# A change to a kernel

A Trainium2 kernel in raw Bass. Each change is traced through the code before it is run; then its result is given, and at the end why.

## The kernel

This version passes the check below. Parts that the changes do not touch are left out, as marked.

~~~python
import numpy as np
import concourse.bass as bass
from concourse import mybir
from contextlib import ExitStack
F32 = mybir.dt.float32
I32 = mybir.dt.int32
U32 = mybir.dt.uint32
ALU = mybir.AluOpType
ACT = mybir.ActivationFunctionType
AX = mybir.AxisListType
P = 128
B, T, D = 8, 512, 128
NC_ = T // P
NT = B * NC_
# ... lines 15 to 18 left out
PAIRS = B // 2
LN_EPS = 1e-5
CE, CH, CAP = 64, 64, 256
ROUTE_SCALE = 2.5
# ... lines 23 to 29 left out
    def sb(self, name, shape, dtype=F32):
        return self.enter_context(self.nc.sbuf_tensor(name, shape, dtype))
# ... lines 32 to 35 left out
class Signal:
    def __init__(self, ctx, nc, name, per=0):
        self.sem = ctx.semaphore(name)
        self.per = per
    def at(self, i, k):
        return i * self.per + k
# ... lines 42 to 65 left out
        self.ctx, self.nc, self.dram = ctx, nc, dram
        self.h_more = self.sb("h", [P, NT + 2 * NC_, D])
        self.h = self.h_more[:, 0:NT, :]
        self.bank = [ctx.enter_context(nc.psum_tensor(f"bank{n}", [P, T], F32)) for n in range(8)]
        self.w = {}
        self.loaded = {}
        self.load_log = []
    def sb(self, name, shape, dtype=F32):
        return self.ctx.enter_context(self.nc.sbuf_tensor(name, shape, dtype))
    def load(self, layer, name):
        src = self.dram[name]
        self.load_log.append(name)
        t = layer.enter_context(self.nc.sbuf_tensor(f"w_{name}_{len(self.load_log)}", list(src.shape), src.dtype))
        s = layer.semaphore(f"loaded_{name}_{len(self.load_log)}")
        self.w[name] = t
        self.loaded[name] = s
        return t, s, src
# ... lines 83 to 89 left out
    ids = m.sb("ids", [P, NT], I32)
# ... lines 91 to 93 left out
        def _(sp):
            for _, t, s, src in loads + rest:
                sp.dma_start(t[:, :], src).then_inc(s, 16)
            sp.wait_ge(gathered[B - 1].sem, 16 * NC_)
            sp.dma_start(m.queues[0:CE * CAP, :].rearrange("(n p r) d -> p n (r d)", p=P, r=4),
                         m.zeros[:, :].rearrange("p (o x) -> p o x", o=1).broadcast_to([P, CE * CAP // T, T])).then_inc(m.queues_zero, 16)
        @block.gpsimd
        def _(pool):
            pool.dma_start(ids[:, :], m.dram["ids"]).then_inc(ids_in.sem, 16)
            pool.wait_ge(ids_in.sem, 16)
            for n in range(NT):
                pool.indirect_dma_start(
                    out=rows[:, n, :], out_offset=None, in_=m.dram["table"],
                    in_offset=bass.IndirectOffsetOnAxis(ap=ids[:, n:n + 1].bitcast(U32), axis=0),
                ).then_inc(gathered[n // NC_].sem, 16)
# ... lines 109 to 122 left out
                nc.tensor.matmul(out[:, :, :], w["ident"][:, :], g[:, :, D:2 * D], start=False, stop=False)
# ... lines 124 to 127 left out
        def _(dve):
            for b in range(B):
                dve.wait_ge(summed.sem, b + 1)
                nc.vector.tensor_copy(m.h[:, b * NC_:(b + 1) * NC_, :],
                                      m.bank[b % 4][:, :].rearrange("p (c d) -> p c d", c=NC_)).then_inc(copied.sem, 1)
# ... lines 133 to 135 left out
    def __init__(self, ctx, nc, m, tag, slots=(0, 1), tiles=NC_):
        self.nc, self.m, self.tiles = nc, m, tiles
        self.slots = slots
# ... lines 139 to 141 left out
        self.root = Signal(ctx, nc, tag + "_norm_root", n)
        self.ready = Signal(ctx, nc, tag + "_norm_ready", n)
    def vector_stats(self, dve, i, src):
        nc, m = self.nc, self.m
        for k, s in enumerate(self.slots):
            for c in range(self.tiles):
                last = nc.vector.bn_stats(m.nstat[s][:, c, :], part(src[k], c))
            last.then_inc(self.step.sem, 1)
# ... lines 150 to 160 left out
    def vector_scale(self, dve, i, src, out):
        nc, m = self.nc, self.m
        for k, s in enumerate(self.slots):
            dve.wait_ge(self.root.sem, self.root.at(i, k + 1))
            for c in range(self.tiles):
                last = nc.vector.tensor_scalar(out[k][:, c, :], part(src[k], c), m.nmv[s][:, c, 0:1],
                                               m.nrstd[s][:, c:c + 1], ALU.subtract, ALU.mult)
            last.then_inc(self.ready.sem, 1)
    def pair(self, i):
        return [self.m.h_more[:, bass.ds((2 * i + s) * NC_, NC_), :] for s in range(2)]
    def vector(self, dve, i, src, out):
        self.vector_stats(dve, i, src)
        self.vector_aggr(dve, i)
        self.vector_scale(dve, i, src, out)
    def gpsimd(self, pool, i):
        for k, s in enumerate(self.slots):
            pool.wait_ge(self.var.sem, self.var.at(i, k + 1))
            self.nc.gpsimd.tensor_tensor(self.m.nrstd[s][:, 0:self.tiles], self.m.nrstd[s][:, 0:self.tiles], self.m.minus_half[:, 0:self.tiles],
                                         ALU.pow).then_inc(self.root.sem, 1)
def linear_attention(ctx, nc, m):
    S = range(2)
    sig = lambda name, per: Signal(ctx, nc, "la_" + name, per)
    norm = Norm(ctx, nc, m, "la")
    xt_ps, xt_sb = sig("xt_ps", 2), sig("xt_sb", 2)
# ... lines 185 to 190 left out
    sc_ps, a_sb = sig("sc_ps", 16), sig("a_sb", 16)
    av_ps, ot_sb = sig("av_ps", 8), sig("ot_sb", 8)
    y_ps, h_sb = sig("y_ps", 2), sig("h_sb", 2)
    NS = NC_ - 1
    XN, XT = m.XN, m.XT
    QT, KT, EX = m.t512a, m.t512b, m.t512c
    KM, A, V, KTOK, ST, OT = m.KM, m.A, m.V, m.KTOK, m.ST, m.OT
# ... lines 198 to 218 left out
                    nc.vector.tensor_tensor_scan(EX[s][:, 0, :], w["ones"][:, :], KT[s][:, :], 0.0, ALU.mult, ALU.add).then_inc(z_step.sem, 1)
# ... lines 220 to 252 left out
        def _(pool):
            norm.gpsimd(pool, 0)
            with pool.Fori(0, PAIRS) as i:
                norm.gpsimd(pool, i + 1)
# ... lines 257 to 291 left out
                        last = nc.tensor.transpose(m.bank[4 * s][:, c * P:(c + 1) * P], XN[s][:, c, :], w["ident"][:, :])
# ... lines 293 to 307 left out
                        last = nc.tensor.transpose(m.bank[4 * s + 1][:, c * P:(c + 1) * P], KT[s][:, c * P:(c + 1) * P], w["ident"][:, :])
# ... lines 309 to 368 left out
    S = range(2)
    sig = lambda name, per: Signal(ctx, nc, "mf_" + name, per)
# ... lines 371 to 373 left out
    late = [(n, *m.load(ctx, n)) for n in ("gfc1", "gfc1_b", "gfc2_rep", "gfc2_b", "task_b1", "b1", "ln_coef", "ln_rows",
                                            "task_b2", "gate_row", "gate_pad")]
# ... lines 376 to 389 left out
    norm, norm2 = Norm(ctx, nc, m, "mf"), Norm(ctx, nc, m, "mf2")
    xt_ps, xt_sb, gh_ps, gh_sb = sig("xt_ps", 2), sig("xt_sb", 2), sig("gh_ps", 2), sig("gh_sb", 2)
    gate_ps, gate_sb, small_ps, small_sb = sig("gate_ps", 0), sig("gate_sb", 0), sig("small_ps", 0), sig("small_sb", 0)
    gs_sb, xn_kept = sig("gs_sb", 2), sig("xn_kept", 32)
    XN = m.XN
    m1_ps, m1_sb, m2_ps, m2_sb = sig("m1_ps", 2), sig("m1_sb", 2), sig("m2_ps", 2), sig("m2_sb", 2)
    f_ps, f_sb, o_ps, r_sb, sc_sb, hb_sb, h_sb = (sig("f_ps", 8), sig("f_sb", 8), sig("o_ps", 2), sig("r_sb", 2), sig("sc_sb", 2),
                                                  sig("hb_sb", 2), sig("h_sb", 2))
    over = lambda v, n=NC_: v.rearrange("p (o t) -> p o t", o=1).broadcast_to([P, n, v.shape[-1]])
    with nc.Block() as block:
        @block.sync
        def _(sp):
            for _, t, sem, src in late:
                sp.dma_start(t[:, :], src).then_inc(sem, 16)
            sp.dma_start(W1, m.dram["W1"]).then_inc(w1_in, 16)
            sp.dma_start(W2, m.dram["W2"]).then_inc(w2_in, 16)
            with sp.Fori(0, PAIRS) as i:
                for s in S:
                    sp.wait_ge(norm.ready.sem, norm.ready.at(i, s + 1))
                    sp.dma_start(m.XNA[:, bass.ds((2 * i + s) * NC_, NC_), :], XN[s][:, :, :]).then_inc(xn_kept.sem, 16)
# ... lines 410 to 436 left out
                    nc.vector.tensor_scalar(gb2[s][:, :], w["ones"][:, 0:P], grow[:, bass.ds(2 * i + s, 1)], w["gate_row"][:, 1:2],
                                            ALU.mult, ALU.add).then_inc(gs_sb.sem, 1)
# ... lines 439 to 467 left out
        def _(pool):
            norm.gpsimd(pool, 0)
            with pool.Fori(0, PAIRS) as i:
                norm.gpsimd(pool, i + 1)
            pool.wait_ge(small_sb.sem, 2)
            with pool.Fori(0, PAIRS) as i:
                for s in S:
                    hs = m.h[:, bass.ds((2 * i + s) * NC_, NC_), :]
                    nc.gpsimd.tensor_tensor(hs, hs, over(lngb[:, D:2 * D]), ALU.add).then_inc(hb_sb.sem, 1)
                norm2.gpsimd(pool, i)
# ... lines 478 to 504 left out
                        last = nc.tensor.transpose(m.bank[4 * s][:, c * P:(c + 1) * P], XN[s][:, c, :], w["ident"][:, :])
# ... lines 506 to 551 left out
def retention(ctx, nc, m):
    S = range(2)
    sig = lambda name, per: Signal(ctx, nc, "re_" + name, per)
    w = m.w
    late = [(n, *m.load(ctx, n)) for n in ("r_wvt", "center", "r_wq", "r_wk", "r_wg", "r_wo", "gn", "decay_q0", "decay_q1", "decay_k")]
    XN, XT, KT, KTOK = m.XN, m.XT, m.t512b, m.KTOK
    G, TH = [m.t512c[s][:, 0, :] for s in S], [m.t512c[s][:, 1, :] for s in S]
    A = [m.big[:, s * 8 * T:(s + 1) * 8 * T].rearrange("p (u c a t) -> p u c a t", u=8, c=2, a=2) for s in S]
    VP = [[m.big[:, (16 + 2 * s + par) * T:(17 + 2 * s + par) * T].rearrange("p (c n) -> p c n", c=NC_) for par in range(2)] for s in S]
    V = [m.big[:, (20 + s) * T:(21 + s) * T].rearrange("p (c n) -> p c n", c=NC_) for s in S]
    Y, SQ = [m.big[:, (22 + s) * T:(23 + s) * T] for s in S], [m.ST[s][:, 1, :] for s in S]
    ST = [m.ST[s][:, 0, :] for s in S]
# ... lines 564 to 568 left out
    norm = Norm(ctx, nc, m, "re")
    wv_ps, wv_sb, zeroed = sig("wv_ps", 0), sig("wv_sb", 0), sig("zeroed", 0)
    xt_ps, xt_sb, q_ps, q_sb, k_ps, k_sb = sig("xt_ps", 2), sig("xt_sb", 2), sig("q_ps", 2), sig("q_sb", 2), sig("k_ps", 2), sig("k_sb", 2)
    g_ps, g_sb, v_ps, v_sb, kt_ps, kt_sb = sig("g_ps", 2), sig("g_sb", 2), sig("v_ps", 2), sig("v_sb", 2), sig("kt_ps", 2), sig("kt_sb", 2)
    st_ps, st_sb, sc_ps, a_sb, av_ps = sig("st_ps", 6), sig("st_sb", 6), sig("sc_ps", 8), sig("a_sb", 16), sig("av_ps", 2)
    sq_sb, y_sb, var_ps, var_sb, root, rstd, wide_ps = (sig("sq_sb", 2), sig("y_sb", 2), sig("var_ps", 2), sig("var_sb", 2), sig("root", 1),
                                                        sig("rstd", 1), sig("wide_ps", 2))
    spread = sig("spread", 2)
    gn_sb, sum_sb, th_sb, z_sb, y_ps, h_sb = sig("gn_sb", 2), sig("sum_sb", 2), sig("th_sb", 2), sig("z_sb", 2), sig("y_ps", 2), sig("h_sb", 2)
    NS = NC_ - 1
    QB, KB, TB, OB = m.bank[0:2], m.bank[2:4], m.bank[6:8], m.bank[4:6]
# ... lines 580 to 584 left out
        def _(sp):
            for _, t, sem, src in late:
                sp.dma_start(t[:, :], src).then_inc(sem, 16)
        @block.gpsimd
        def _(pool):
            for s in S:
                for par in range(2):
                    nc.gpsimd.memset(VP[s][par][:, :, :], 0.0).then_inc(zeroed.sem, 1)
            pool.wait_ge(zeroed.sem, 4)
            for i in range(PAIRS):
                norm.gpsimd(pool, i)
# ... lines 596 to 709 left out
                        last = nc.tensor.transpose(TB[s][:, c * P:(c + 1) * P], XN[s][:, c, :], w["ident"][:, :])
# ... lines 711 to 725 left out
                        last = nc.tensor.transpose(KB[s][:, c * P:(c + 1) * P], KT[s][:, c * P:(c + 1) * P], w["ident"][:, :])
# ... lines 727 to 785 left out
                        last = nc.tensor.matmul(OB[s][:, c * P:(c + 1) * P], SQ[s][:, c * P:(c + 1) * P], w["ident"][:, :], start=True, stop=True)
# ... lines 787 to 817 left out
def balanced_experts(ctx, nc, m):
    S = range(2)
    E, M, ITERS = 8, T // 8, 8
    BE = B * E
    sig = lambda name, per: Signal(ctx, nc, "be_" + name, per)
    w = m.w
    late = [(n, *m.load(ctx, n)) for n in ("gate_w", "experts", "later_expert")]
    XN, XT, XTA = m.XN, m.XT, m.XTA
    G = m.big[:, 0:NC_ * BE]
# ... lines 827 to 838 left out
    norm = Norm(ctx, nc, m, "be")
    xt_ps, xt_sb, xt_kept, lg_ps, lg_sb = sig("xt_ps", 2), sig("xt_sb", 2), sig("xt_kept", 32), sig("lg_ps", 2), sig("lg_sb", 2)
# ... lines 841 to 846 left out
    y_ps, yw_sb, yr_sb, h_sb = sig("y_ps", 8), sig("yw_sb", 8), sig("yr_sb", 8), sig("h_sb", 2)
    with nc.Block() as block:
# ... lines 849 to 866 left out
        def _(dve):
# ... lines 868 to 880 left out
            nc.vector.tensor_copy(colsum[:, :], m.w["ones"][:, 0:BE]).then_inc(lg_sb.sem, 1)
# ... lines 882 to 897 left out
            def link(ins):
                chain[0] += 1
                ins.then_inc(pick.sem, 1)
                dve.wait_ge(pick.sem, chain[0])
# ... lines 902 to 915 left out
            link(nc.vector.tensor_tensor_scan(PRE[0:BE, :], w["ones"][0:BE, :], EQ[0:BE, :], 0.0, ALU.mult, ALU.add))
# ... lines 917 to 925 left out
            with dve.Fori(0, PAIRS) as i:
                hs = [m.h[:, bass.ds((2 * i + s) * NC_, NC_), :] for s in S]
# ... lines 928 to 947 left out
        def _(pool):
            norm.gpsimd(pool, 0)
            with pool.Fori(0, PAIRS) as i:
                norm.gpsimd(pool, i + 1)
# ... lines 952 to 1016 left out
class Top2:
# ... lines 1018 to 1027 left out
    def vector(self, dve, i, values):
        nc, E, rows = self.nc, self.E, self.rows
        over = lambda v: v.rearrange("p (n o) -> p n o", o=1).broadcast_to([P, rows, E])
        n = [0]
        def link(ins):
            n[0] += 1
            ins.then_inc(self.step.sem, 1)
            dve.wait_ge(self.step.sem, self.step.at(i, n[0]))
# ... lines 1036 to 1045 left out
def attention_and_experts(ctx, nc, m):
    S = range(2)
    U, GQ, CG = 64, 64, 4
# ... lines 1049 to 1053 left out
    late = [(n, *m.load(ctx, n)) for n in ("a_wx", "a_wt", "a_bt", "a_wa", "a_ba", "router", "ramp")]
    XN, XT = m.XN, m.XT
# ... lines 1056 to 1061 left out
    EX = [m.t512a[g] for g in range(2)]
# ... lines 1063 to 1066 left out
    xt_ps, xt_sb, kq_ps, kq_sb, xa_kept = sig("xt_ps", 2), sig("xt_sb", 2), sig("kq_ps", 2), sig("kq_sb", 2), sig("xa_kept", 32)
# ... lines 1068 to 1071 left out
    E, H = 8, 256
    HB = H // P
    UNITS = [(e, s) for e in range(E) for s in S]
    NU = len(UNITS)
# ... lines 1076 to 1087 left out
    TH = lambda u: m.ST[0][:, u // 2 % 2, half(u)]
# ... lines 1089 to 1093 left out
    top = Top2(ctx, nc, m, "rf", 2, E)
    x_ps, x_sb, lg_ps, lg_sb = sig("xt_ps", 1), sig("xt_sb", 1), sig("lg_ps", 1), sig("lg_sb", 1)
    wstep, e2_in, e2_sb, w_sb = sig("wstep", 4), sig("e2_in", 1), sig("e2_sb", 1), sig("w_sb", 1)
    gu_ps, th_sb, a1_sb, ac_sb = sig("gu_ps", NU), sig("th_sb", NU), sig("a1_sb", NU), sig("ac_sb", NU)
    at_ps, at_sb, dn, y_ps, h_sb = sig("at_ps", NU // 2), sig("at_sb", NU // 2), sig("dn", NU // 2), sig("y_ps", 1), sig("h_sb", 1)
    zeroed = sig("zeroed", 0)
    GU = lambda u: m.bank[3 + u % 3]
    TR, OUT = m.bank[6], m.bank[7][:, 0:2 * D]
# ... lines 1102 to 1109 left out
    COUNT = PAIRS * NC_
# ... lines 1111 to 1114 left out
    with nc.Block() as block:
        @block.sync
        def _(sp):
            for _, t, sem, src in late:
                sp.dma_start(t[:, :], src).then_inc(sem, 16)
            sp.wait_ge(ones_in.sem, 1)
            with sp.Fori(0, PAIRS) as i:
                for s in S:
                    sp.wait_ge(norm.ready.sem, norm.ready.at(i, s + 1))
                    sp.dma_start(XA[:, bass.ds((2 * i + s) * NC_, NC_), 0:D], XN[s][:, :, :]).then_inc(xa_kept.sem, 16)
            sp.dma_start(wgu[:, :, :].rearrange("p e n -> p (e n)"), m.dram["wgu"]).then_inc(wgu_in, 16)
            sp.dma_start(wd[:, :, :, :].rearrange("p e a d -> p (e a d)"), m.dram["wdown"]).then_inc(wd_in, 16)
        @block.gpsimd
        def _(pool):
            nc.gpsimd.memset(XA[:, :, D:D + 1], 1.0).then_inc(ones_in.sem, 1)
            nc.gpsimd.memset(zero[:, :], 0.0).then_inc(zeroed.sem, 1)
            norm.gpsimd(pool, 0)
            with pool.Fori(0, PAIRS) as i:
                norm.gpsimd(pool, i + 1)
            with pool.Fori(0, COUNT) as n:
                norm2.gpsimd(pool, n)
        @block.vector
        def _(dve):
# ... lines 1138 to 1160 left out
            def route(j, tile, step):
# ... lines 1162 to 1176 left out
                if step == SHARES:
# ... lines 1178 to 1184 left out
                    over = lambda v: v.rearrange("p (n o) -> p n o", o=1).broadcast_to([P, 2, E])
# ... lines 1186 to 1400 left out
def batch_attention(ctx, nc, m):
# ... lines 1402 to 1404 left out
    late = [(n, *m.load(ctx, n)) for n in ("b_w", "b_b", "b_col", "first_row", "head_win")]
    L = B
# ... lines 1407 to 1409 left out
    V = [m.big[:, o + n * L * D:o + (n + 1) * L * D] for n in range(2)]
    QT, KT = m.big[:, o + 2 * L * D:o + 3 * L * D], m.big[:, o + 3 * L * D:o + 4 * L * D]
    QK = [m.KM[l // 4][:, 2 * (l % 4):2 * (l % 4) + 2, :].rearrange("p a t -> p (a t)") for l in range(L)]
    SC, MK, EX, SH = m.t512a[0][:, :], m.t512a[1][:, :], m.t512b[0][:, :], m.t512b[1][:, :]
    slot = lambda l: 2 * (l % 4) + l // 4
    mx = ctx.sb("ba_mx", [P, L * NH])
    some = ctx.sb("ba_some", [P, L * NH])
    XN, XT = m.XN, m.XT
    TURN = [m.bank[0], m.bank[1]]
    QP, KP, VP = [m.bank[2], m.bank[3]], [m.bank[0], m.bank[1]], [m.bank[2], m.bank[3]]
    SP, SPT, OUT = m.bank[4], m.bank[5], [m.bank[6], m.bank[7]]
    norm = Norm(ctx, nc, m, "ba")
    xt_ps, xt_sb, q_ps, q_sb, k_ps, k_sb, v_ps, v_sb = (sig(n, 2) for n in ("xt_ps", "xt_sb", "q_ps", "q_sb", "k_ps", "k_sb", "v_ps", "v_sb"))
    qk, sc_ps, sh_sb, sct_ps, st, ex_in, ex_sb = sig("qk", L), sig("sc_ps", 2), sig("sh_sb", 1), sig("sct_ps", 1), sig("st", 8), sig("ex_in", 1), sig("ex_sb", 1)
    pv, sum_ps, h_sb = sig("pv", L), sig("sum_ps", 2), sig("h_sb", 2)
# ... lines 1425 to 1431 left out
    with nc.Block() as block:
        @block.sync
        def _(sp):
            for _, t, s, src in late:
                sp.dma_start(t[:, :], src).then_inc(s, 16)
        @block.gpsimd
        def _(pool):
            for c in range(NC_):
                norm.gpsimd(pool, c)
        @block.vector
        def _(dve):
# ... lines 1443 to 1449 left out
            for c in range(NC_):
# ... lines 1451 to 1468 left out
                def link(ins):
                    n[0] += 1
                    ins.then_inc(st.sem, 1)
                    dve.wait_ge(st.sem, st.at(c, n[0]))
# ... lines 1473 to 1518 left out
        def _(pe):
            for name in ("b_w", "first_row", "b_b", "head_win"):
                pe.wait_ge(m.loaded[name], 16)
            def project(c):
# ... lines 1523 to 1529 left out
                for s in S:
# ... lines 1531 to 1533 left out
                    nc.tensor.matmul(QP[s][:, :], w["b_w"][:, 0:D], XT[s][:, :], start=True, stop=True).then_inc(q_ps.sem, 1)
                for s in S:
                    nc.tensor.matmul(KP[s][:, :], w["b_w"][:, D:2 * D], XT[s][:, :], start=True, stop=True).then_inc(k_ps.sem, 1)
# ... lines 1537 to 1546 left out
            for c in range(NC_):
# ... lines 1548 to 1566 left out
                for half in S:
                    pe.wait_ge(pv.sem, pv.at(c, 4 * half + 4))
                    if c:
                        pe.wait_ge(h_sb.sem, h_sb.at(c - 1, half + 1))
# ... lines 1571 to 1575 left out
def capacity_mixture(ctx, nc, m):
    m.w13 = ctx.sb("w13", [P, CE, 2 * CH])
    m.w13_in, m.w2_in = ctx.semaphore("loaded_w13"), ctx.semaphore("loaded_w2")
    m.w2 = m.big[:, NT * D:NT * D + CE // 2 * 2 * D].rearrange("p (q n) -> p q n", n=2 * D)
    m.place = ctx.sb("place", [P, PAIRS, 4 * NC_])
    m.share = ctx.sb("share", [P, PAIRS, 4 * NC_])
    capacity_routing(ctx, nc, m)
    capacity_experts(ctx, nc, m)
    capacity_combine(ctx, nc, m)
def capacity_routing(ctx, nc, m):
# ... lines 1586 to 1612 stand in the diff
            for _, t, sem, src in late:
# ... lines 1614 to 1631 stand in the diff
                        for k in range(2):
# ... lines 1633 to 1743 stand in the diff
    S = range(2)
    sig = lambda name, per: Signal(ctx, nc, "ce_" + name, per)
    w = m.w
    w13, w2 = m.w13, m.w2
    QC = CAP // P
    X = [m.KM[0][:, u, :] for u in range(UN)]
    Y = [m.KM[1][:, u, :] for u in range(UN)]
    XT = [m.XT[s] for s in S]
    TH = [m.t512a[s] for s in S]
# ... lines 1753 to 1756 left out
    x_free, xt_ps, xt_sb, gu_ps, th_sb, a_sb = (sig(n, UN) for n in ("x_free", "xt_ps", "xt_sb", "gu_ps", "th_sb", "a_sb"))
    aa_sb, at_ps, at_sb, y_ps, y_sb = (sig(n, UN) for n in ("aa_sb", "at_ps", "at_sb", "y_ps", "y_sb"))
# ... lines 1759 to 1768 left out
    with nc.Block() as block:
        @block.sync
        def _(sp):
            with sp.Fori(0, NI) as i:
                for u in range(UN):
                    sp.wait_ge(x_free.sem, x_free.at(i, u + 1))
                    sp.dma_start(nd(X[u]), rows(m.queues, i * UN + u)).then_inc(x_in[u].sem, 16)
# ... lines 1776 to 1791 left out
        def _(dve):
            with dve.Fori(0, NI) as i:
                def last_part(u):
                    dve.wait_ge(y_ps.sem, y_ps.at(i, u + 1))
# ... lines 1796 to 1813 left out
        def _(act):
            with act.Fori(0, NI) as i:
                for u in range(UN + 2):
# ... lines 1817 to 1821 left out
                    if 1 <= u <= UN:
# ... lines 1823 to 1826 left out
                        nc.scalar.activation(TH[v % 2][:, 0:2 * QC * CH].rearrange("p (a f) -> p a f", f=CH),
                                             GU(v)[:, :].rearrange("p (a f) -> p a f", f=2 * CH)[:, :, 0:CH], ACT.Tanh, scale=0.5).then_inc(th_sb.sem, 1)
                    if 2 <= u:
                        v = u - 2
                        act.wait_ge(at_ps.sem, at_ps.at(i, v + 1))
                        if v >= ROOM:
                            act.wait_ge(y_ps.sem, y_ps.at(i, v - ROOM + 1))
                        nc.scalar.copy(AT[v % 2], AP_(v)[:, 0:QC * P]).then_inc(at_sb.sem, 1)
                act.wait_ge(y_ps.sem, y_ps.at(i, UN))
        @block.tensor
        def _(pe):
            pe.wait_ge(m.w13_in, 16)
            pe.wait_ge(m.w2_in, 16)
            with pe.Fori(0, NI) as i:
                for u in range(UN + 3):
                    if u < UN:
                        pe.wait_ge(x_in[u].sem, x_in[u].at(i, 16))
                        if u >= ROOM:
                            pe.wait_ge(xt_sb.sem, xt_sb.at(i, u - ROOM + 1))
                        for n in range(2 * QC):
                            last = nc.tensor.transpose(XP(u)[:, n * P:(n + 1) * P], X[u][:, n * P:(n + 1) * P], w["ident"][:, :])
                        last.then_inc(xt_ps.sem, 1)
                    if 1 <= u <= UN:
                        v = u - 1
                        pe.wait_ge(xt_sb.sem, xt_sb.at(i, v + 1))
# ... lines 1852 to 1869 left out
                    if 3 <= u:
                        v = u - 3
                        pe.wait_ge(at_sb.sem, at_sb.at(i, v + 1))
                        if v >= ROOM:
                            pe.wait_ge(y_sb.sem, y_sb.at(i, v - ROOM + 1))
                        wp = w2[:, bass.ds(i * UN + v, 1), :].rearrange("p o n -> p (o n)")
                        for c in range(QC):
                            last = nc.tensor.matmul(YP(v)[:, c * 2 * D:(c + 1) * 2 * D], AT[v % 2][:, c * P:(c + 1) * P], wp, start=True, stop=True)
                        last.then_inc(y_ps.sem, 1)
# ... lines 1879 to 1890 stand in the diff
            for b in range(B):
                sp.wait_ge(summed.sem, b + 1)
                sp.dma_start(m.out[b, :, :].rearrange("(c p) d -> p c d", p=P), m.h[:, b * NC_:(b + 1) * NC_, :]).then_inc(stored.sem, 16)
            sp.wait_ge(stored.sem, 16 * B)
        @block.gpsimd
        def _(pool):
            pool.wait_ge(idx_sb.sem, 1)
# ... lines 1898 to 1915 stand in the diff
                        last = nc.vector.scalar_tensor_tensor(h, Y[b % 4][:, k, c, :], m.share[:, b // 2, q:q + 1], h, ALU.mult, ALU.add)
# ... lines 1917 to 1928 stand in the diff
    m.XT = [m.sb(f"XT{s}", [P, T]) for s in range(2)]
    m.t512a = [m.sb(f"t512a{s}", [P, T]) for s in range(2)]
    m.t512b = [m.sb(f"t512b{s}", [P, T]) for s in range(2)]
    m.t512c = [m.sb(f"t512c{s}", [P, 2, T]) for s in range(2)]
    m.KM = [m.sb(f"KM{s}", [P, NH, T]) for s in range(2)]
    m.A = [m.big[:, s * 4 * T:(s + 1) * 4 * T].rearrange("p (a c t) -> p a c t", a=4, c=NC_) for s in range(2)]
# ... lines 1935 to 1942 left out
def build(nc, dram, out, upto=None):
    whole = Layer(nc)
    with whole:
# ... lines 1946 to 1951 left out
        m.queues_zero = whole.semaphore("queues_zero")
# ... lines 1953 to 1955 left out
            def _(pool):
                nc.gpsimd.memset(m.minus_half[:, :], -0.5)
                nc.gpsimd.memset(m.zeros[:, :], 0.0)
                nc.gpsimd.memset(m.h_more[:, NT:NT + 2 * NC_, :], 0.0)
# ... lines 1960 to 1967 left out
                def _(sp):
                    sp.dma_start(out.rearrange("b (c p) d -> p (b c) d", p=P), m.h[:, :, :]).then_inc(stored, 16)
                    sp.wait_ge(stored, 16)
LAYERS = [token_conv, linear_attention, modulated_ffn, retention, balanced_experts, attention_and_experts,
          batch_attention, capacity_mixture]
def laid_out(inputs):
    a = {k: np.asarray(v) for k, v in inputs.items()}
    row = lambda x: np.ascontiguousarray(x)
# ... lines 1976 to 1982 left out
    E, R = 8, 16
# ... lines 1984 to 2025 left out
    out["ramp"] = row(np.tile(np.arange(64, 0, -1, dtype=np.float32), (P, 1)))
    out["wgu"] = row(np.concatenate([a["L2_ffn_w_gate"], a["L2_ffn_w_up"]], axis=2).transpose(1, 0, 2).reshape(P, -1))
    out["wdown"] = row(a["L2_ffn_w_down"].reshape(8, 2, P, D).transpose(2, 0, 1, 3).reshape(P, -1))
    qkv = lambda x: x.reshape((NH, 3, DH) + x.shape[1:]).swapaxes(0, 1).reshape(x.shape)
    out["b_w"] = row(qkv(a["L3_attn_W"]).T)
    out["b_b"] = row(np.tile(qkv(a["L3_attn_b"])[2 * D:], (P, 1)))
    out["b_col"] = row(qkv(a["L3_attn_b"]).reshape(3, P).T)
# ... lines 2033 to 2038 stand in the diff
        out[n] = row(a["L3_ffn_" + n])
    out["w13"] = row(np.concatenate([a["L3_ffn_w1"], a["L3_ffn_w3"]], axis=2).transpose(1, 0, 2).reshape(P, -1))
    w2 = a["L3_ffn_w2"].reshape(CE // 2, 2, CH, D)
    pairs = np.zeros((2, CH, CE // 2, 2, D), w2.dtype)
    for e in range(2):
        pairs[e, :, :, e] = w2[:, e].transpose(1, 0, 2)
# ... lines 2045 to 2058 left out
~~~

## The check

Each version is built for the chip and then run in the instruction-level simulator with its race detector on. The run must end, and the outputs must be finite and agree with the reference within bounds. A version can fail by a data race, a semaphore race, a deadlock, NaN or inf, wrong values, a read of memory that it has not written, or a refusal by the build. The simulator fills memory that was never written with NaN and refuses most reads of bytes that still belong to an earlier tile.

## Change 1, to the kernel above

~~~diff
--- before.py
+++ after.py
@@ -1586,27 +1586,30 @@
     S = range(2)
     sig = lambda name, per: Signal(ctx, nc, "cr_" + name, per)
     w = m.w
-    late = [(n, *m.load(ctx, n)) for n in ("c_gate", "ramp", "earlier", "spare", "sw1", "sw3", "sw2")]
+    late = [(n, *m.load(ctx, n)) for n in ("c_gate", "iota", "earlier", "spare", "sw1", "sw3", "sw2")]
     R8 = 2 * NC_
-    XN, XT = m.XN, m.XT
-    sc = ctx.sb("cr_sc", [P, R8, CE])
-    M = ctx.sb("cr_m", [P, R8, CE])
-    CU = ctx.sb("cr_cu", [P, R8 + 1, CE])
-    base = ctx.sb("cr_base", [P, CE])
-    pos, val, slot, alt = (ctx.sb("cr_" + n, [P, 2, R8]) for n in ("pos", "val", "slot", "alt"))
+    R9 = R8 + 1
+    XNA = m.big[:, 0:NT * D].rearrange("p (n d) -> p n d", d=D)
+    XT = [m.XT, m.t512a]
+    area = [m.KM[s][:, :, :].rearrange("p a t -> p (a t)") for s in S]
+    ne = lambda v: v.rearrange("p (n e) -> p n e", e=CE)
+    en = lambda v: v.rearrange("p (e n) -> p e n", n=R9)
+    SC = [area[0][:, p * T:(p + 1) * T] for p in S]
+    OH = [ne(area[0][:, (2 + k) * T:(3 + k) * T]) for k in S]
+    M, INCL, KEEP = (area[1][:, n * CE * R9:(n + 1) * CE * R9] for n in range(3))
+    v8 = ctx.sb("cr_v8", [P, R8, 8])
+    i8 = ctx.sb("cr_i8", [P, R8, 8], U32)
+    ids, pos, val, slot, alt, part_of = (ctx.sb("cr_" + n, [P, 2, R8]) for n in ("ids", "pos", "val", "slot", "alt", "part"))
     sidx = ctx.sb("cr_sidx", [P, PAIRS, 2 * R8], I32)
-    XNA = m.big[:, 0:NT * D].rearrange("p (n d) -> p n d", d=D)
     vsum = ctx.sb("cr_vsum", [P, R8])
-    SG = [m.t512a[s] for s in S]
-    norm = Norm(ctx, nc, m, "cr")
-    top = Top2(ctx, nc, m, "cr", R8, CE)
-    xt_ps, xt_sb, lg_ps, ex_sb, one = sig("xt_ps", 2), sig("xt_sb", 2), sig("lg_ps", 1), sig("ex_sb", 1), sig("one", 2)
-    g_ps, u_ps, th_sb, a_sb, y_ps, h_sb = sig("g_ps", 2), sig("u_ps", 2), sig("th_sb", 2), sig("a_sb", 4), sig("y_ps", 2), sig("h_sb", 2)
-    cu, cu_sb, pos_ps, pst, idx_sb, kept, scattered = sig("cu", R8 + 2), sig("cu_sb", 1), sig("pos_ps", 1), sig("pst", 13), sig("idx_sb", 1), sig("kept", 2), sig("scattered", 0)
-    based, xn_kept = sig("based", 0), sig("xn_kept", 32)
-    G = lambda s: m.bank[2 + 4 * s]
-    U = lambda s: m.bank[3 + 4 * s]
-    OUT = lambda s: m.bank[4 * s]
+    norms = [Norm(ctx, nc, m, f"cr{p}", slots=(2 * p, 2 * p + 1)) for p in S]
+    B_STEPS, C_STEPS = 8, 12
+    xt_ps, xt_sb, lg_ps, sc_sb = sig("xt_ps", 2), sig("xt_sb", 2), sig("lg_ps", 1), sig("sc_sb", 1)
+    bst, cst, cu_sb, pos_ps, idx_sb, kept = sig("bst", B_STEPS), sig("cst", C_STEPS), sig("cu_sb", 1), sig("pos_ps", 1), sig("idx_sb", 1), sig("kept", 1)
+    scattered, keep_in = sig("scattered", 0), sig("keep_in", 0)
+    TB = lambda i, s: m.bank[2 * (i % 2) + s]
+    LG, COUNT = (lambda i: m.bank[4 + i % 2]), (lambda i: m.bank[6 + i % 2])
+    tiles = lambda i, s: XNA[:, (2 * i + s) * NC_:(2 * i + s + 1) * NC_, :]
     with nc.Block() as block:
         @block.sync
         def _(sp):
@@ -1614,18 +1617,10 @@
                 sp.dma_start(t[:, :], src).then_inc(sem, 16)
             sp.dma_start(m.w13[:, :, :].rearrange("p e n -> p (e n)"), m.dram["w13"]).then_inc(m.w13_in, 16)
             sp.dma_start(m.w2.rearrange("p q n -> p (q n)"), m.dram["w2_pairs"]).then_inc(m.w2_in, 16)
-            with sp.Fori(0, PAIRS) as i:
-                for s in S:
-                    sp.wait_ge(norm.ready.sem, norm.ready.at(i, s + 1))
-                    sp.dma_start(XNA[:, bass.ds((2 * i + s) * NC_, NC_), :], XN[s][:, :, :]).then_inc(xn_kept.sem, 16)
         @block.gpsimd
         def _(pool):
-            nc.gpsimd.memset(base[:, :], 0.0).then_inc(based.sem, 1)
-            pool.wait_ge(m.queues_zero, 16)
-            norm.gpsimd(pool, 0)
-            for i in range(PAIRS):
-                norm.gpsimd(pool, i + 1)
-                pool.wait_ge(xn_kept.sem, 32 * (i + 1))
+            def scatter(i):
+                pool.wait_ge(norms[i % 2].ready.sem, norms[i % 2].ready.at(i // 2, 2))
                 pool.wait_ge(idx_sb.sem, i + 1)
                 for s in S:
                     for c in range(NC_):
@@ -1633,111 +1628,141 @@
                             q = k * R8 + s * NC_ + c
                             pool.indirect_dma_start(
                                 out=m.queues, out_offset=bass.IndirectOffsetOnAxis(ap=sidx[:, i, q:q + 1].bitcast(U32), axis=0),
-                                in_=XNA[:, (2 * i + s) * NC_ + c, :], in_offset=None).then_inc(scattered.sem, 16)
+                                in_=tiles(i, s)[:, c, :], in_offset=None).then_inc(scattered.sem, 16)
+            root = lambda i: norms[i % 2].gpsimd(pool, i // 2)
+            nc.gpsimd.memset(KEEP, 1.0).then_inc(keep_in.sem, 1)
+            pool.wait_ge(keep_in.sem, 1)
+            nc.gpsimd.memset(en(KEEP)[:, :, 0:1], 0.0).then_inc(keep_in.sem, 1)
+            root(0)
+            root(1)
+            pool.wait_ge(m.queues_zero, 16)
+            for i in range(PAIRS):
+                if i + 2 < PAIRS:
+                    root(i + 2)
+                scatter(i)
             pool.wait_ge(scattered.sem, 16 * 2 * NT)
         @block.vector
         def _(dve):
-            dve.wait_ge(based.sem, 1)
-            for n in ("ramp", "spare"):
-                dve.wait_ge(m.loaded[n], 16)
-            norm.vector(dve, 0, norm.pair(0), XN)
-            with dve.Fori(0, PAIRS) as i:
-                hs = norm.pair(i)
-                flat = lambda v: v.rearrange("p n e -> p (n e)")
-                dve.wait_ge(ex_sb.sem, ex_sb.at(i, 1))
-                nc.vector.tensor_scalar(flat(sc[:, :, :]), flat(sc[:, :, :]), 1.0, None, ALU.add).then_inc(one.sem, 1)
-                dve.wait_ge(one.sem, one.at(i, 1))
-                nc.vector.reciprocal(flat(sc[:, :, :]), flat(sc[:, :, :])).then_inc(one.sem, 1)
-                dve.wait_ge(one.sem, one.at(i, 2))
-                top.vector(dve, i, sc[:, :, :])
-                nc.vector.tensor_copy(CU[:, 0, :], base[:, :]).then_inc(cu.sem, 1)
-                nc.vector.tensor_tensor(M[:, :, :], top.oh[0][:, :, :], top.oh[1][:, :, :], ALU.add).then_inc(cu.sem, 1)
-                for n in range(R8):
-                    dve.wait_ge(cu.sem, cu.at(i, n + 2))
-                    last = nc.vector.tensor_tensor(CU[:, n + 1, :] if n + 1 < R8 else base[:, :], CU[:, n, :], M[:, n, :], ALU.add)
-                    last.then_inc(cu.sem, 1)
-                dve.wait_ge(cu.sem, cu.at(i, R8 + 2))
-                nc.vector.tensor_tensor(vsum[:, :], top.v[:, 0, :], top.v[:, 1, :], ALU.add).then_inc(cu_sb.sem, 1)
-                for s in S:
-                    dve.wait_ge(th_sb.sem, th_sb.at(i, s + 1))
-                    nc.vector.scalar_tensor_tensor(SG[s][:, :], SG[s][:, :], 1.0, G(s)[:, :], ALU.add, ALU.mult).then_inc(a_sb.sem, 1)
-                for s in S:
-                    dve.wait_ge(a_sb.sem, a_sb.at(i, s + 1))
-                    dve.wait_ge(u_ps.sem, u_ps.at(i, s + 1))
-                    nc.vector.tensor_tensor(SG[s][:, :], SG[s][:, :], U(s)[:, :], ALU.mult).then_inc(a_sb.sem, 1)
+            def stats(i):
+                norms[i % 2].vector_stats(dve, i // 2, norms[i % 2].pair(i))
+                norms[i % 2].vector_aggr(dve, i // 2)
+            def scale(i):
+                norms[i % 2].vector_scale(dve, i // 2, norms[i % 2].pair(i), [tiles(i, s) for s in S])
+            def choose(i):
                 n = [0]
                 def link(ins):
                     n[0] += 1
-                    ins.then_inc(pst.sem, 1)
-                    dve.wait_ge(pst.sem, pst.at(i, n[0]))
-                norm.vector_stats(dve, i + 1, norm.pair(i + 1))
-                norm.vector_aggr(dve, i + 1)
-                dve.wait_ge(pos_ps.sem, pos_ps.at(i, 1))
-                count = m.bank[5][:, :].rearrange("p (n e) -> p n e", e=CE)
+                    ins.then_inc(bst.sem, 1)
+                    dve.wait_ge(bst.sem, bst.at(i, n[0]))
+                sc = ne(SC[i % 2])
+                over = lambda v: v.rearrange("p (n o) -> p n o", o=1).broadcast_to([P, R8, CE])
+                iota = w["iota"][:, :].rearrange("p (o e) -> p o e", o=1).broadcast_to([P, R8, CE])
+                dve.wait_ge(sc_sb.sem, i + 1)
+                for t in range(R8):
+                    last = nc.vector.max(v8[:, t, :], sc[:, t, :])
+                link(last)
+                for t in range(R8):
+                    last = nc.vector.max_index(i8[:, t, :], v8[:, t, :], sc[:, t, :])
+                link(last)
+                link(nc.vector.tensor_copy(ids[:, :, :].rearrange("p k n -> p n k"), i8[:, :, 0:2]))
                 for k in range(2):
-                    link(nc.vector.tensor_tensor(top.oh[k][:, :, :], top.oh[k][:, :, :], count, ALU.mult))
-                    link(nc.vector.tensor_reduce(pos[:, k, :], top.oh[k][:, :, :], AX.X, ALU.add))
+                    last = nc.vector.tensor_tensor(OH[k], iota, over(ids[:, k, :]), ALU.is_equal)
+                link(last)
+                if i:
+                    link(nc.vector.tensor_copy(en(M)[:, :, 0], en(INCL)[:, :, R8]))
+                else:
+                    link(nc.vector.memset(en(M)[:, :, 0], 0.0))
+                link(nc.vector.tensor_tensor(en(M)[:, :, 1:R9].rearrange("p e n -> p n e"), OH[0], OH[1], ALU.add))
+                nc.vector.tensor_tensor_scan(INCL, KEEP, M, 0.0, ALU.mult, ALU.add).then_inc(cu_sb.sem, 1)
+                link(nc.vector.tensor_tensor(vsum[:, :], v8[:, :, 0], v8[:, :, 1], ALU.add))
+                link(nc.vector.tensor_scalar(vsum[:, :], vsum[:, :], 1e-20, None, ALU.add))
+                assert n[0] == B_STEPS
+            def place(i):
+                n = [0]
+                def link(ins):
+                    n[0] += 1
+                    ins.then_inc(cst.sem, 1)
+                    dve.wait_ge(cst.sem, cst.at(i, n[0]))
+                kn = lambda v: v.rearrange("p o (k n) -> p (o k) n", k=2)
+                spare = w["spare"][:, i * 2 * R8:(i + 1) * 2 * R8].rearrange("p (k n) -> p k n", k=2)
+                dve.wait_ge(pos_ps.sem, i + 1)
+                count = ne(COUNT(i)[:, :])
+                for k in range(2):
+                    link(nc.vector.tensor_tensor(OH[k], OH[k], count, ALU.mult))
+                for k in range(2):
+                    link(nc.vector.tensor_reduce(pos[:, k, :], OH[k], AX.X, ALU.add))
+                link(nc.vector.scalar_tensor_tensor(slot[:, :, :], ids[:, :, :], float(CAP), pos[:, :, :], ALU.mult, ALU.add))
                 link(nc.vector.tensor_scalar(val[:, :, :], pos[:, :, :], float(CAP), None, ALU.is_lt))
-                link(nc.vector.tensor_scalar(slot[:, :, :], top.r[:, :, :], -float(CAP), float(CE * CAP), ALU.mult, ALU.add))
-                link(nc.vector.tensor_tensor(slot[:, :, :], slot[:, :, :], pos[:, :, :], ALU.add))
-                link(nc.vector.tensor_tensor(alt[:, :, :], slot[:, :, :], w["spare"][:, bass.ds(i * (2 * R8), 2 * R8)].rearrange("p (k n) -> p k n", k=2), ALU.subtract))
+                link(nc.vector.tensor_tensor(alt[:, :, :], slot[:, :, :], spare, ALU.subtract))
                 link(nc.vector.tensor_tensor(alt[:, :, :], alt[:, :, :], val[:, :, :], ALU.mult))
-                link(nc.vector.tensor_tensor(alt[:, :, :], alt[:, :, :], w["spare"][:, bass.ds(i * (2 * R8), 2 * R8)].rearrange("p (k n) -> p k n", k=2), ALU.add))
-                nc.vector.tensor_copy(sidx[:, bass.ds(i, 1), :].rearrange("p o (k n) -> p (o k) n", k=2), alt[:, :, :]).then_inc(idx_sb.sem, 1)
-                link(nc.vector.tensor_scalar(vsum[:, :], vsum[:, :], 1e-20, None, ALU.add))
+                link(nc.vector.tensor_tensor(alt[:, :, :], alt[:, :, :], spare, ALU.add))
+                nc.vector.tensor_copy(kn(sidx[:, i:i + 1, :]), alt[:, :, :]).then_inc(idx_sb.sem, 1)
                 link(nc.vector.reciprocal(vsum[:, :], vsum[:, :]))
-                link(nc.vector.scalar_tensor_tensor(top.v[:, :, :], top.v[:, :, :], ROUTE_SCALE, val[:, :, :], ALU.mult, ALU.mult))
-                nc.vector.tensor_tensor(m.place[:, bass.ds(i, 1), :].rearrange("p o (k n) -> p (o k) n", k=2), slot[:, :, :], val[:, :, :], ALU.mult).then_inc(kept.sem, 1)
-                nc.vector.tensor_tensor(m.share[:, bass.ds(i, 1), :].rearrange("p o (k n) -> p (o k) n", k=2), top.v[:, :, :],
-                                        vsum[:, :].rearrange("p (o n) -> p o n", o=1).broadcast_to([P, 2, R8]), ALU.mult).then_inc(kept.sem, 1)
-                dve.wait_ge(xn_kept.sem, xn_kept.at(i, 32))
-                norm.vector_scale(dve, i + 1, norm.pair(i + 1), XN)
-                for s in S:
-                    dve.wait_ge(y_ps.sem, y_ps.at(i, s + 1))
-                    nc.vector.scalar_tensor_tensor(hs[s], OUT(s)[:, :].rearrange("p (c d) -> p c d", c=NC_), 0.5, hs[s], ALU.mult, ALU.add).then_inc(h_sb.sem, 1)
-                dve.wait_ge(h_sb.sem, h_sb.at(i, 2))
-                dve.wait_ge(kept.sem, kept.at(i, 2))
-                dve.wait_ge(idx_sb.sem, idx_sb.at(i, 1))
+                link(nc.vector.scalar_tensor_tensor(part_of[:, :, :], v8[:, :, 0:2].rearrange("p n k -> p k n"), ROUTE_SCALE, val[:, :, :], ALU.mult, ALU.mult))
+                nc.vector.tensor_tensor(kn(m.place[:, i:i + 1, :]), slot[:, :, :], val[:, :, :], ALU.mult).then_inc(kept.sem, 1)
+                link(nc.vector.tensor_tensor(kn(m.share[:, i:i + 1, :]), part_of[:, :, :],
+                                             vsum[:, :].rearrange("p (o n) -> p o n", o=1).broadcast_to([P, 2, R8]), ALU.mult))
+                assert n[0] == C_STEPS
+                dve.wait_ge(kept.sem, i + 1)
+                dve.wait_ge(idx_sb.sem, i + 1)
+            for n in ("iota", "spare"):
+                dve.wait_ge(m.loaded[n], 16)
+            dve.wait_ge(keep_in.sem, 2)
+            stats(0)
+            scale(0)
+            stats(1)
+            scale(1)
+            stats(2)
+            for i in range(PAIRS):
+                choose(i)
+                if i + 2 < PAIRS:
+                    scale(i + 2)
+                if i + 3 < PAIRS:
+                    stats(i + 3)
+                place(i)
         @block.scalar
         def _(act):
-            with act.Fori(0, PAIRS) as i:
+            for i in range(PAIRS):
                 for s in S:
                     act.wait_ge(xt_ps.sem, xt_ps.at(i, s + 1))
-                    nc.scalar.copy(XT[s][:, :], m.bank[4 * s][:, :]).then_inc(xt_sb.sem, 1)
-                act.wait_ge(lg_ps.sem, lg_ps.at(i, 1))
-                nc.scalar.activation(sc[:, :, :].rearrange("p n e -> p (n e)"), m.bank[1][:, :], ACT.Exp, scale=-1.0).then_inc(ex_sb.sem, 1)
-                for s in S:
-                    act.wait_ge(g_ps.sem, g_ps.at(i, s + 1))
-                    nc.scalar.activation(SG[s][:, :], G(s)[:, :], ACT.Tanh, scale=0.5).then_inc(th_sb.sem, 1)
+                    if i >= 2:
+                        act.wait_ge(lg_ps.sem, i - 1)
+                    nc.scalar.copy(XT[i % 2][s][:, :], TB(i, s)[:, :]).then_inc(xt_sb.sem, 1)
+                act.wait_ge(lg_ps.sem, i + 1)
+                if i >= 2:
+                    act.wait_ge(cu_sb.sem, i - 1)
+                nc.scalar.activation(SC[i % 2], LG(i)[:, :], ACT.Sigmoid).then_inc(sc_sb.sem, 1)
         @block.tensor
         def _(pe):
-            for name in ("c_gate", "earlier", "sw1", "sw3", "sw2"):
-                pe.wait_ge(m.loaded[name], 16)
-            with pe.Fori(0, PAIRS) as i:
-                for s in S:
-                    pe.wait_ge(norm.ready.sem, norm.ready.at(i, s + 1))
+            def gate(i):
+                for s in S:
+                    pe.wait_ge(norms[i % 2].ready.sem, norms[i % 2].ready.at(i // 2, s + 1))
+                    if i >= 2:
+                        pe.wait_ge(xt_sb.sem, xt_sb.at(i - 2, s + 1))
                     for c in range(NC_):
-                        last = nc.tensor.transpose(m.bank[4 * s][:, c * P:(c + 1) * P], XN[s][:, c, :], w["ident"][:, :])
+                        last = nc.tensor.transpose(TB(i, s)[:, c * P:(c + 1) * P], tiles(i, s)[:, c, :], w["ident"][:, :])
                     last.then_inc(xt_ps.sem, 1)
                 for s in S:
                     pe.wait_ge(xt_sb.sem, xt_sb.at(i, s + 1))
+                    if i >= 2:
+                        pe.wait_ge(sc_sb.sem, i - 1)
                     for c in range(NC_):
                         n = s * NC_ + c
-                        last = nc.tensor.matmul(m.bank[1][:, n * CE:(n + 1) * CE], XT[s][:, c * P:(c + 1) * P], w["c_gate"][:, :], start=True, stop=True)
+                        last = nc.tensor.matmul(LG(i)[:, n * CE:(n + 1) * CE], XT[i % 2][s][:, c * P:(c + 1) * P], w["c_gate"][:, :], start=True, stop=True)
                 last.then_inc(lg_ps.sem, 1)
-                for s in S:
-                    nc.tensor.matmul(G(s)[:, :], w["sw1"][:, :], XT[s][:, :], start=True, stop=True).then_inc(g_ps.sem, 1)
-                    nc.tensor.matmul(U(s)[:, :], w["sw3"][:, :], XT[s][:, :], start=True, stop=True).then_inc(u_ps.sem, 1)
-                pe.wait_ge(cu_sb.sem, cu_sb.at(i, 1))
-                flat = lambda v: v.rearrange("p n e -> p (n e)")
-                nc.tensor.matmul(m.bank[5][:, :], w["earlier"][:, :], flat(M[:, :, :]), start=True, stop=False)
-                nc.tensor.matmul(m.bank[5][:, :], w["ones"][:, 0:P], flat(CU[:, 0:R8, :]), start=False, stop=True).then_inc(pos_ps.sem, 1)
-                for s in S:
-                    pe.wait_ge(a_sb.sem, a_sb.at(i, s + 3))
-                    for c in range(NC_):
-                        last = nc.tensor.matmul(OUT(s)[:, c * P:(c + 1) * P], SG[s][:, c * P:(c + 1) * P], w["sw2"][:, :], start=True, stop=True)
-                    last.then_inc(y_ps.sem, 1)
-                pe.wait_ge(h_sb.sem, h_sb.at(i, 2))
+            for name in ("c_gate", "earlier"):
+                pe.wait_ge(m.loaded[name], 16)
+            gate(0)
+            gate(1)
+            for i in range(PAIRS):
+                pe.wait_ge(cu_sb.sem, i + 1)
+                if i >= 2:
+                    pe.wait_ge(cst.sem, cst.at(i - 2, 2))
+                count = ne(COUNT(i)[:, :])
+                nc.tensor.matmul(count, w["earlier"][:, :], en(M)[:, :, 1:R9].rearrange("p e n -> p n e"), start=True, stop=False)
+                nc.tensor.matmul(count, w["ones"][:, 0:P], en(INCL)[:, :, 0:R8].rearrange("p e n -> p n e"), start=False, stop=True).then_inc(pos_ps.sem, 1)
+                if i + 2 < PAIRS:
+                    gate(i + 2)
 def capacity_experts(ctx, nc, m):
     UN = 8
     NI = CE // 2 // UN
@@ -1879,12 +1904,17 @@
                 pe.wait_ge(y_sb.sem, y_sb.at(i, UN))
 def capacity_combine(ctx, nc, m):
     R8 = 2 * NC_
-    sig = lambda name: Signal(ctx, nc, "cc_" + name)
+    sig = lambda name, per=0: Signal(ctx, nc, "cc_" + name, per)
+    w = m.w
     idx = ctx.sb("cc_idx", [P, PAIRS, 2 * R8], I32)
     Y = [m.KM[b // 2 % 2][:, 4 * (b % 2):4 * (b % 2) + 2, :].rearrange("p k (c d) -> p k c d", c=NC_) for b in range(4)]
+    XNA = m.big[:, 0:NT * D].rearrange("p (n d) -> p n d", d=D)
+    XT, SG = m.XT, [m.t512a[s][:, :] for s in range(2)]
+    TB, G, U, OUT = ((lambda b, n=n: m.bank[2 * n + b % 2]) for n in range(4))
     idx_sb, summed, first = sig("idx_sb"), sig("summed"), sig("first")
-    got = [sig(f"got{b}") for b in range(B)]
+    got = [[sig(f"got{b}_{k}") for k in range(2)] for b in range(B)]
     stored = sig("stored")
+    xt_ps, xt_sb, g_ps, u_ps, th_sb, a1_sb, a_sb, y_ps, h_sb = (sig(n) for n in ("xt_ps", "xt_sb", "g_ps", "u_ps", "th_sb", "a1_sb", "a_sb", "y_ps", "h_sb"))
     with nc.Block() as block:
         @block.sync
         def _(sp):
@@ -1898,18 +1928,28 @@
             for b in range(B):
                 if b >= 4:
                     pool.wait_ge(summed.sem, b - 3)
-                for c in range(NC_):
-                    for k in range(2):
+                for k in range(2):
+                    for c in range(NC_):
                         q = k * R8 + b % 2 * NC_ + c
                         pool.indirect_dma_start(
                             out=Y[b % 4][:, k, c, :], out_offset=None, in_=m.results,
-                            in_offset=bass.IndirectOffsetOnAxis(ap=idx[:, b // 2, q:q + 1].bitcast(U32), axis=0)).then_inc(got[b].sem, 16)
+                            in_offset=bass.IndirectOffsetOnAxis(ap=idx[:, b // 2, q:q + 1].bitcast(U32), axis=0)).then_inc(got[b][k].sem, 16)
         @block.vector
         def _(dve):
-            nc.vector.tensor_copy(idx[:, :, :], m.place[:, :, :]).then_inc(idx_sb.sem, 1)
-            for b in range(B):
-                dve.wait_ge(got[b].sem, 16 * 2 * NC_)
+            def shared_products(b):
+                dve.wait_ge(th_sb.sem, b + 1)
+                nc.vector.scalar_tensor_tensor(SG[b % 2], SG[b % 2], 1.0, G(b)[:, :], ALU.add, ALU.mult).then_inc(a1_sb.sem, 1)
+                dve.wait_ge(a1_sb.sem, b + 1)
+                dve.wait_ge(u_ps.sem, b + 1)
+                nc.vector.tensor_tensor(SG[b % 2], SG[b % 2], U(b)[:, :], ALU.mult).then_inc(a_sb.sem, 1)
+            def shared_sum(b):
+                dve.wait_ge(y_ps.sem, b + 1)
+                h = m.h[:, b * NC_:(b + 1) * NC_, :]
+                nc.vector.scalar_tensor_tensor(h, OUT(b)[:, :].rearrange("p (c d) -> p c d", c=NC_), 0.5, h, ALU.mult, ALU.add).then_inc(h_sb.sem, 1)
+            def routed_sum(b):
+                dve.wait_ge(h_sb.sem, b + 1)
                 for k in range(2):
+                    dve.wait_ge(got[b][k].sem, 16 * NC_)
                     for c in range(NC_):
                         q = k * R8 + b % 2 * NC_ + c
                         h = m.h[:, b * NC_ + c, :]
@@ -1917,12 +1957,57 @@
                     last.then_inc((summed if k else first).sem, 1)
                     if k == 0:
                         dve.wait_ge(first.sem, b + 1)
+            nc.vector.tensor_copy(idx[:, :, :], m.place[:, :, :]).then_inc(idx_sb.sem, 1)
+            shared_products(0)
+            for b in range(B):
+                if b + 1 < B:
+                    shared_products(b + 1)
+                shared_sum(b)
+                routed_sum(b)
+        @block.scalar
+        def _(act):
+            def gate(b):
+                act.wait_ge(g_ps.sem, b + 1)
+                nc.scalar.activation(SG[b % 2], G(b)[:, :], ACT.Tanh, scale=0.5).then_inc(th_sb.sem, 1)
+            for b in range(B + 1):
+                if b < B:
+                    act.wait_ge(xt_ps.sem, b + 1)
+                    if b >= 2:
+                        act.wait_ge(u_ps.sem, b - 1)
+                    nc.scalar.copy(XT[b % 2][:, :], TB(b)[:, :]).then_inc(xt_sb.sem, 1)
+                if b >= 1:
+                    if b >= 3:
+                        act.wait_ge(y_ps.sem, b - 2)
+                    gate(b - 1)
+        @block.tensor
+        def _(pe):
+            for b in range(B + 1):
+                if b < B:
+                    if b >= 2:
+                        pe.wait_ge(xt_sb.sem, b - 1)
+                    for c in range(NC_):
+                        last = nc.tensor.transpose(TB(b)[:, c * P:(c + 1) * P], XNA[:, b * NC_ + c, :], w["ident"][:, :])
+                    last.then_inc(xt_ps.sem, 1)
+                if b >= 1:
+                    v = b - 1
+                    pe.wait_ge(a_sb.sem, v + 1)
+                    if v >= 2:
+                        pe.wait_ge(h_sb.sem, v - 1)
+                    for c in range(NC_):
+                        last = nc.tensor.matmul(OUT(v)[:, c * P:(c + 1) * P], SG[v % 2][:, c * P:(c + 1) * P], w["sw2"][:, :], start=True, stop=True)
+                    last.then_inc(y_ps.sem, 1)
+                if b < B:
+                    pe.wait_ge(xt_sb.sem, b + 1)
+                    if b >= 2:
+                        pe.wait_ge(a_sb.sem, b - 1)
+                    nc.tensor.matmul(G(b)[:, :], w["sw1"][:, :], XT[b % 2][:, :], start=True, stop=True).then_inc(g_ps.sem, 1)
+                    nc.tensor.matmul(U(b)[:, :], w["sw3"][:, :], XT[b % 2][:, :], start=True, stop=True).then_inc(u_ps.sem, 1)
 def workspace(m):
     m.big = m.sb("big", [P, 12288 + 0])
-    m.nstat = [m.sb(f"nstat{s}", [P, NC_, 6]) for s in range(2)]
-    m.nmv = [m.sb(f"nmv{s}", [P, NC_, 2]) for s in range(2)]
-    m.nrstd = [m.sb(f"nrstd{s}", [P, NC_]) for s in range(2)]
-    m.fence = m.sb("fence", [P, 2])
+    m.nstat = [m.sb(f"nstat{s}", [P, NC_, 6]) for s in range(4)]
+    m.nmv = [m.sb(f"nmv{s}", [P, NC_, 2]) for s in range(4)]
+    m.nrstd = [m.sb(f"nrstd{s}", [P, NC_]) for s in range(4)]
+    m.fence = m.sb("fence", [P, 4])
     m.pool_fence = m.sb("pool_fence", [P, 2])
     m.minus_half = m.sb("minus_half", [P, 64])
     m.XN = [m.sb(f"XN{s}", [P, NC_, D]) for s in range(2)]
@@ -2033,6 +2118,7 @@
     out["first_row"] = np.repeat((p == 0).astype(np.float32)[:, None], P, axis=1)
     out["head_win"] = np.concatenate([np.zeros((P, 24)), p[:, None] // DH == np.arange(NH)[None], np.zeros((P, 24))], axis=1).astype(np.float32)
     out["c_gate"] = row(a["L3_ffn_gate_w"].T)
+    out["iota"] = row(np.tile(np.arange(CE, dtype=np.float32), (P, 1)))
     out["earlier"] = row((p[:, None] < p[None, :]).astype(np.float32))
     out["spare"] = row((CE * CAP + np.arange(2 * NT)[None, :] * P + p[:, None]).astype(np.float32))
     for n in ("sw1", "sw3", "sw2"):
~~~

### Trace

1. Hunks in order.
   - Routing setup: `ramp` becomes `iota`. XNA is written directly in `m.big[:, 0:4096]`. XT is `m.XT` and `m.t512a`; SC, OH, M, INCL and KEEP sit in KM. There are two Norms, on slots (0,1) and (2,3).
   - Sync: the XN→XNA DMAs go.
   - Pool: KEEP memsets, `root`, `scatter`.
   - Vector: `stats`, `scale`, `choose`, `place`.
   - Scalar: Sigmoid replaces Exp.
   - Tensor: `gate` plus two count matmuls. The shared expert (sw1, sw3, sw2) leaves this block, and so do its three load waits.
   - Combine: the shared expert arrives, with G, U, OUT, TB on eight banks; `got` is split by k.
   - Workspace: norm buffers grow to four, fence to 4 columns. Host: `iota` added.

2. Extents. XNA is 32·128 = 4096 columns, and `m.w2` starts at `NT * D` = 4096 and takes 32·256 = 8192, ending at 12288. M, INCL and KEEP take 3·64·9 = 1728 columns of KM[1]; QK's indexing shows 8·512 = 4096. SC and OH take 2048 columns of KM[0]. All fit and are disjoint.

3. Link counts. `choose`: max, max_index, ids copy, OH, column 0, M sum, vsum, vsum+1e-20 = 8 = B_STEPS; the scan carries `cu_sb` instead. `place`: 2 products, 2 reduces, slot, val, three alt, reciprocal, part_of, share = 12 = C_STEPS. The asserts hold.

4. Does the scan give the right counts? `en(KEEP)[:, :, 0:1]` is 0, so each expert's run restarts at M column 0: zero for i=0, else `INCL[:, :, R8]` of the previous pair. INCL column n is then base plus tiles 0..n-1, and PE reads columns 0..7 through `ones` and M columns 1..8 through `earlier`. That is the old CU and M. KEEP is ordered by `keep_in` 1 on Pool and 2 on Vector.

5. Can choose(i+1) read INCL before the scan lands, or overwrite M under PE? place(i) first waits `pos_ps` ≥ i+1; that increment follows PE's wait on `cu_sb` i+1 and both matmuls. Both orders hold, i=3 included.

6. Routing PSUM. TB uses banks 0-3, LG 4-5, COUNT 6-7. For i=2: transposes wait `xt_sb.at(0, s+1)`; LG matmuls wait `sc_sb` 1; COUNT(2) waits `cst.at(0, 2)` = 2, that is, both products reading COUNT(0) are done. XT[0] is rewritten after `lg_ps` 1, and SC[0] after `cu_sb` 1, which follows the linked max and max_index. i=3 is the same with 14 for the count wait.

7. Routing deadlock? Vector does stats/scale 0 and 1, stats(2), choose(0), scale(2), stats(3), place(0). Pool does root 0, 1, 2, then scatter(0), which needs `idx_sb` 1 from place(0). scale(2) needs only root(2), already earlier on Pool. Then root(3) follows scatter(0), and scale(3) comes after place(0). PE's count(i) precedes gate(i+2), so place(i) never waits on it. No cycle.

8. Slots: `ids*256 + pos`, with iota 0..63, equals the old `CE*CAP - CAP*r` for ramp 64..1. Spare slice i·16..(i+1)·16 ends at 64 = 2·NT. v8 has one PSUM-free input, OH one tensor and a broadcast; operands are on legal engines. Scatter sources XNA after `ready.at(i // 2, 2)`. The aggr lines are left out; fence width follows four slots.

9. Combine banks: TB 0-1, G 2-3, U 4-5, OUT 6-7; `n=n` binds. At b=2, TB(2) waits `xt_sb` 1, OUT(1) waits `a_sb` 2, G(2) waits `a_sb` 1, after products(0) read G(0) and U(0). At v=2, OUT(2) waits `h_sb` 1. XT[0] is recopied after `u_ps` 1; SG[0] is rewritten by Tanh (b=3, gate 2) after `y_ps` 1. Vector's products(b+1) comes before sum(b): products(1) needs U(1), issued after OUT(0), which needs only `a_sb` 1. At the tail, b=8 on PE does OUT(7) only, and Scalar gate(7) waits `y_ps` 6. No cycle, no shared bank in flight.

10. Gathers: `got[b][k]` gets 4·16 = 64 and is waited for `16 * NC_` = 64. Y reuse at b=4 waits `summed` 1. h: `h_sb` b+1 precedes the routed sum; `first` separates k=0 and k=1; the store follows `summed`.

11. Does XNA survive the experts block to combine? The printed buffers there, such as KM, XT, t512a, w13 and w2, are none of them in `big[:, 0:4096]`. Lines 1753 to 1756 (the A and AT placement) are left out, so nothing can be closed about them.

12. Who makes sw1, sw3 and sw2 available in combine? Before, PE ran `for name in ("c_gate", "earlier", "sw1", "sw3", "sw2"): pe.wait_ge(m.loaded[name], 16)`. After, it is `("c_gate", "earlier")`. SP still issues `sp.dma_start(t[:, :], src).then_inc(sem, 16)` for all seven, each on its own semaphore. Combine's tensor block is wholly new text: its waits are `xt_sb`, `a_sb` and `h_sb`. It reads `w["sw1"]` and `w["sw3"]` at b=0 and `w["sw2"]` at b=1. No printed wait on those three semaphores remains on any engine.

13. Is there another path? In the experts block PE waits `m.w13_in` and `m.w2_in`, for DMAs issued later on the same SP queue. The Trainium skill's DMA page says completion is not FIFO per issuing engine and that only a DMA's own full increment of 16 says its data landed; a later DMA's semaphore does not vouch for an earlier one. SP reaching the end of its block shows issue, not completion; the final stores' explicit `sp.wait_ge(stored.sem, 16 * B)` fits that. No chain from summed or scattered touches these loads either. So the write of sw1 and the matmul reading it are unordered. In time the small loads should have landed long before combine, so wrong values or NaN are unlikely; the fault is the missing order, which a race detector sees whatever the timing.

14. Weighing. Deadlock, counts, banks and indices close. The one fault printed is the read of sw1, sw3 and sw2 with no wait, present on every schedule, met first at G(0) in combine. It could pass only if the detector treats same-queue DMAs, via `w13_in`, as ordered, or if an unseen line waits on these loads. The forecast is a data race between the weight DMAs and the shared expert's matmuls.

Verdict before the run: it fails with a data race (chance of passing: 30 in 100).

### Result

The version passed the check. It also gave the right result on a Trainium2 chip.

## Why change 1 passed

A near version deadlocked:

~~~text
DeadlockException: Deadlock detected!
simulate(): machine quiescent with 17 timeline(s) still parked — deadlock:
  core 0 I-16445: parked on SemWait { wait: SyncWait { sync_type: semaphore, id: 140, ant_name: Some("cr_idx_sb"), wait_mode: sem_ge_imm, wait_value: Some(2), wait_reg: None }, receive_overhead_ns: 8 }
  core 0 I-16832: parked on SemWait { wait: SyncWait { sync_type: semaphore, id: 137, ant_name: Some("cr_cst"), wait_mode: sem_ge_imm, wait_value: Some(15), wait_reg: None }, receive_overhead_ns: 7 }
[cut]
~~~

From that version to this one:

~~~diff
--- before.py
+++ after.py
@@ -1604,7 +1604,7 @@
     vsum = ctx.sb("cr_vsum", [P, R8])
     norms = [Norm(ctx, nc, m, f"cr{p}", slots=(2 * p, 2 * p + 1)) for p in S]
-    B_STEPS, C_STEPS = 8, 14
+    B_STEPS, C_STEPS = 8, 12
     xt_ps, xt_sb, lg_ps, sc_sb = sig("xt_ps", 2), sig("xt_sb", 2), sig("lg_ps", 1), sig("sc_sb", 1)
-    bst, cst, cu_sb, pos_ps, idx_sb, kept = sig("bst", B_STEPS), sig("cst", C_STEPS), sig("cu_sb", 1), sig("pos_ps", 1), sig("idx_sb", 1), sig("kept", 2)
+    bst, cst, cu_sb, pos_ps, idx_sb, kept = sig("bst", B_STEPS), sig("cst", C_STEPS), sig("cu_sb", 1), sig("pos_ps", 1), sig("idx_sb", 1), sig("kept", 1)
     scattered, keep_in = sig("scattered", 0), sig("keep_in", 0)
     TB = lambda i, s: m.bank[2 * (i % 2) + s]
@@ -1703,4 +1703,5 @@
                 link(nc.vector.tensor_tensor(kn(m.share[:, i:i + 1, :]), part_of[:, :, :],
                                              vsum[:, :].rearrange("p (o n) -> p o n", o=1).broadcast_to([P, 2, R8]), ALU.mult))
+                assert n[0] == C_STEPS
                 dve.wait_ge(kept.sem, i + 1)
                 dve.wait_ge(idx_sb.sem, i + 1)
~~~

Every `link` in `place` waits for `cst.at(i, n[0])`, that is `i * C_STEPS + n[0]`, so the constant must equal the links made per pair: two products, two reductions, slot, val, three `alt` operations, reciprocal, `part_of` and share, which is 12. `C_STEPS = 12` matches, and `assert n[0] == C_STEPS` checks it while the program is written.

The near version had 14. Pair 0 raised `cst` to 12; the first link of pair 1 made it 13 and waited for 14 + 1 = 15. That is the parked `cr_cst` wait of 15. With Vector stopped, `idx_sb` stayed at 1, and the parked `cr_idx_sb` wait of 2 is most likely Pool's `pool.wait_ge(idx_sb.sem, i + 1)` in `scatter(1)`. The rule comes from the code and the message agrees. The `kept` change from 2 to 1 is inert, since its only wait is `kept.sem, i + 1`.

With 12, PE's `cst.at(i - 2, 2)` is 2 and 14, reached once both products have read that bank's counts.

The dropped waits on `sw1`, `sw3` and `sw2` drew no report. Why is not printed.

The trace in hindsight. Steps 12 and 13 carried the wrong forecast. The missing printed waits are real: `for name in ("c_gate", "earlier"):` no longer covers `sw1`, `sw3` and `sw2`. The false step was "the fault is the missing order, which a race detector sees whatever the timing", which assumed the checker's notion of order from the DMA page without a printed basis.

The printed code did show facts for a lower certainty: these loads precede `w13` and `w2` on the same SP queue, PE waits for `m.w13_in` and `m.w2_in`, and a whole block lies before the first use. Step 14 named that escape but ranked it low. Step 13's "a later DMA's semaphore does not vouch for an earlier one" is also too broad. The DMA page denies completion order per issuing engine in general, and its case is a later DMA that runs on fewer SDMA engines. The same page says that each engine's semaphore increment lands only after every earlier write from that engine, and that a 128-partition tile runs on all 16. By that account `m.w13_in` at 16 also covers the earlier loads of `sw1`, `sw3` and `sw2`. Whether the race detector reasons this way is not printed, and the page's own advice remains to wait for the first DMA's semaphore, which no printed line does for these three.

Step 3 counted 12 correctly, and step 6's 14 is also right. Neither said what a larger constant would cause.

To carry over. When a per-trip semaphore base such as `C_STEPS` is set by hand, count the increments of one trip and compute the first wait of the second trip. When waits on loads are dropped as their users move to a later block, look for a later wait that may cover them, and record a missing wait as a risk, without taking it as proven that the order is missing or that the checker reports it.
